# On-chip one-hot selection of the first edge tile's feature rows, and an on-chip spread of the attention weight row

A Trainium2 kernel in raw Bass, reviewed for correctness before it was run.

## The reference

~~~python
import numpy as np
import jax
import jax.numpy as jnp
def _softmax(x, axis=-1):
    return jax.nn.softmax(x, axis=axis)
def _gelu(x):
    return jax.nn.gelu(x, approximate=True)
def _silu(x):
    return jax.nn.silu(x)
def _sigmoid(x):
    return jax.nn.sigmoid(x)
def _layernorm(x, axis=-1, eps=1e-05):
    m = jnp.mean(x, axis=axis, keepdims=True)
    v = jnp.var(x, axis=axis, keepdims=True)
    return (x - m) / jnp.sqrt(v + eps)
def _scatter_add(tgt, idx, src, axis=0):
    return tgt.at[idx].add(src)
def _segment_sum(src, seg, n):
    return jax.ops.segment_sum(src, seg, n)
kernel_name = 'mk_gnn_preln_d2_gnn_r64_27f813'
def setup_inputs(seed: int=0):
    np.random.seed(seed)
    _w = jnp.asarray
    def _rec_inputs():
        import jax
        import jax.numpy as jnp
        _gk = jax.random.key(seed)
        x = -0.0003929 + 0.9999 * jax.random.normal(jax.random.fold_in(_gk, 1), (256, 1024), jnp.float32)
        _s = jax.random.randint(jax.random.fold_in(_gk, 2), (4096,), 0, 256, jnp.int32)
        _d = jax.random.randint(jax.random.fold_in(_gk, 3), (4096,), 0, 256, jnp.int32)
        _loop = jnp.arange(256, dtype=jnp.int32)
        src = jnp.concatenate([_s, _d, _loop])
        dst = jnp.concatenate([_d, _s, _loop])
        _o = jnp.argsort(dst, stable=True)
        src = src[_o]
        dst = dst[_o]
        edge_weight = -0.000130211 + 0.031236 * jax.random.normal(jax.random.fold_in(_gk, 13), (8448,), jnp.float32)
        return (x, src, dst, edge_weight)
    x, src, dst, edge_weight = _rec_inputs()
    def _L0_gnn_setup():
        import jax, jax.numpy as jnp
        import numpy as np
        NH, NO = (64, 192)
        N = NH + NO
        E_HH, E_OO, E_HO = (128, 640, 256)
        E = E_HH + E_OO + E_HO
        D = 1024
        key = jax.random.key(seed)
        ks = jax.random.split(key, 12)
        w = lambda k, s: jax.random.normal(k, s, jnp.float32) * 0.02
        return {'n_f': jax.random.normal(ks[0], (N, D), jnp.float32), 'W_hh': w(ks[1], (2 * D, D)), 'b_hh': jnp.zeros((D,), jnp.float32), 'W_oo': w(ks[2], (2 * D, D)), 'b_oo': jnp.zeros((D,), jnp.float32), 'W_ho': w(ks[3], (2 * D, D)), 'b_ho': jnp.zeros((D,), jnp.float32), 'W_a': w(ks[4], (D, 1)), 'b_a': jnp.zeros((1,), jnp.float32), 'W_hn': w(ks[5], (2 * D, D)), 'b_hn': jnp.zeros((D,), jnp.float32), 'W_on': w(ks[6], (2 * D, D)), 'b_on': jnp.zeros((D,), jnp.float32), 'edge_src': jax.random.randint(ks[7], (E,), 0, N, jnp.int32), 'edge_dst': jax.random.randint(ks[8], (E,), 0, N, jnp.int32)}
    _L0_gnn_all = _L0_gnn_setup()
    _L0_gnn_in = {k: v for k, v in _L0_gnn_all.items() if k in ('W_hh', 'b_hh', 'W_oo', 'b_oo', 'W_ho', 'b_ho', 'W_a', 'b_a', 'W_hn', 'b_hn', 'W_on', 'b_on')}
    del _L0_gnn_all
    def _L1_gnn_setup():
        import jax, jax.numpy as jnp
        import numpy as np
        INDIM = 1024
        OUTDIM = 1024
        NNZ = 1024
        N = 50000
        key = jax.random.key(seed)
        k1, k2, k3, k4, k5 = jax.random.split(key, 5)
        x = jax.random.normal(k1, (N, INDIM), dtype=jnp.float32)
        stdv = np.sqrt(6.0 / (INDIM + OUTDIM))
        nnz_weight = jax.random.uniform(k2, (NNZ,), dtype=jnp.float32, minval=-stdv, maxval=stdv)
        bias = jax.random.normal(k3, (OUTDIM,), dtype=jnp.float32) * 0.02
        row = jax.random.randint(k4, (NNZ,), 0, OUTDIM, dtype=jnp.int64)
        col = jax.random.randint(k5, (NNZ,), 0, INDIM, dtype=jnp.int64)
        edge_index = jnp.stack([row, col])
        return {'x': x, 'nnz_weight': nnz_weight, 'bias': bias, 'edge_index': edge_index}
    _L1_gnn_all = _L1_gnn_setup()
    _L1_gnn_in = {k: v for k, v in _L1_gnn_all.items() if k in ('bias',)}
    del _L1_gnn_all
    return {'x': x, 'src': src, 'dst': dst, 'edge_weight': edge_weight, 'L0_gnn_W_hh': _L0_gnn_in['W_hh'], 'L0_gnn_b_hh': _L0_gnn_in['b_hh'], 'L0_gnn_W_oo': _L0_gnn_in['W_oo'], 'L0_gnn_b_oo': _L0_gnn_in['b_oo'], 'L0_gnn_W_ho': _L0_gnn_in['W_ho'], 'L0_gnn_b_ho': _L0_gnn_in['b_ho'], 'L0_gnn_W_a': _L0_gnn_in['W_a'], 'L0_gnn_b_a': _L0_gnn_in['b_a'], 'L0_gnn_W_hn': _L0_gnn_in['W_hn'], 'L0_gnn_b_hn': _L0_gnn_in['b_hn'], 'L0_gnn_W_on': _L0_gnn_in['W_on'], 'L0_gnn_b_on': _L0_gnn_in['b_on'], 'L1_gnn_bias': _L1_gnn_in['bias']}
def reference(x, src, dst, edge_weight, L0_gnn_W_hh, L0_gnn_b_hh, L0_gnn_W_oo, L0_gnn_b_oo, L0_gnn_W_ho, L0_gnn_b_ho, L0_gnn_W_a, L0_gnn_b_a, L0_gnn_W_hn, L0_gnn_b_hn, L0_gnn_W_on, L0_gnn_b_on, L1_gnn_bias):
    import jax
    import jax.numpy as jnp
    def _L0_gnn_ref(n_f, W_hh, b_hh, W_oo, b_oo, W_ho, b_ho, W_a, b_a, W_hn, b_hn, W_on, b_on, edge_src, edge_dst):
        import jax, jax.numpy as jnp
        import numpy as np
        NH, NO = (64, 192)
        N = NH + NO
        E_HH, E_OO, E_HO = (128, 640, 256)
        E = E_HH + E_OO + E_HO
        D = 1024
        feat = jnp.concatenate([n_f[edge_src], n_f[edge_dst]], axis=1)
        e_hh = jax.nn.relu(feat[:E_HH] @ W_hh + b_hh)
        e_oo = jax.nn.relu(feat[E_HH:E_HH + E_OO] @ W_oo + b_oo)
        e_ho = jax.nn.relu(feat[E_HH + E_OO:] @ W_ho + b_ho)
        e_f = jnp.concatenate([e_hh, e_oo, e_ho], axis=0)
        logit = (e_f @ W_a + b_a)[:, 0]
        m = jax.lax.stop_gradient(jax.ops.segment_max(logit, edge_dst, num_segments=N))
        ex = jnp.exp(logit - m[edge_dst])
        den = jax.ops.segment_sum(ex, edge_dst, num_segments=N)
        alpha = ex / den[edge_dst]
        z_f = jax.ops.segment_sum(alpha[:, None] * n_f[edge_src], edge_dst, num_segments=N)
        nf2 = jnp.concatenate([n_f, z_f], axis=1)
        h_new = jax.nn.relu(nf2[:NH] @ W_hn + b_hn)
        o_new = jax.nn.relu(nf2[NH:] @ W_on + b_on)
        return jnp.concatenate([h_new, o_new], axis=0)
    def _L1_gnn_ref(x, nnz_weight, bias, edge_index):
        import jax, jax.numpy as jnp
        import numpy as np
        INDIM = 1024
        OUTDIM = 1024
        NNZ = 1024
        N = 50000
        row, col = (edge_index[0], edge_index[1])
        W = jnp.zeros((OUTDIM, INDIM), dtype=nnz_weight.dtype).at[row, col].add(nnz_weight)
        return x @ W.T + bias
    edge_index = jnp.stack([src, dst])
    h = jnp.maximum(_layernorm(x, axis=-1), 0.0)
    x = x + _L0_gnn_ref(h, L0_gnn_W_hh, L0_gnn_b_hh, L0_gnn_W_oo, L0_gnn_b_oo, L0_gnn_W_ho, L0_gnn_b_ho, L0_gnn_W_a, L0_gnn_b_a, L0_gnn_W_hn, L0_gnn_b_hn, L0_gnn_W_on, L0_gnn_b_on, src, dst)
    h = jnp.maximum(_layernorm(x, axis=-1), 0.0)
    x = x + _L1_gnn_ref(h, edge_weight, L1_gnn_bias, edge_index)
    return x
_drawn_inputs = setup_inputs
def setup_inputs(seed=0):
    import zlib
    import numpy as np
    out = dict(_drawn_inputs(seed))
    spreads = {'L0_gnn_b_hh': (0.0, 2.0),
     'L0_gnn_b_oo': (0.0, 2.0),
     'L0_gnn_b_ho': (0.0, 0.8),
     'L0_gnn_b_hn': (0.0, 0.1),
     'L0_gnn_b_on': (0.0, 0.1)}
    factors = {'L0_gnn_W_hh': 21.838,
     'L0_gnn_W_oo': 8.0,
     'L0_gnn_W_ho': 8.0,
     'L0_gnn_W_a': 8.0,
     'L1_gnn_bias': 2.968}
    for name, (base, spread) in spreads.items():
        noise = np.random.default_rng([zlib.crc32(name.encode()), seed]).standard_normal(out[name].shape)
        drawn = base * np.exp(spread * noise) if base else spread * noise
        out[name] = jnp.asarray(drawn.astype(out[name].dtype))
    for name, factor in factors.items():
        out[name] = (out[name] * factor).astype(out[name].dtype)
    return out
~~~

## The kernel before

This version passed the check below.

Parts that the change does not touch are left out, as marked.

~~~python
import concourse.bass as bass
from concourse import mybir
from contextlib import ExitStack
P = 128
N = 256
NT = N // P
D = 1024
KC = D // P
HALF = 512
E = 8448
ET = E // P
NH = 64
OO_TILES = 5
BEFORE_OO = 48
HO = list(range(1 + OO_TILES, ET))
OO = list(range(1, 1 + OO_TILES))
LOT = 3
HH_LOT = 6
FEW_LOT = 9
def lots():
    end = len(HO) - LOT
    parts = [HO[i:i + LOT] for i in range(0, BEFORE_OO, LOT)] + [OO[:LOT], OO[LOT:]]
# ... lines 23 to 25 left out
LOTS = lots()
NLOTS = len(LOTS)
EARLY = list(range(1 + OO_TILES))
ENTRY = [len(EARLY) + sum(map(len, LOTS[:g])) for g in range(NLOTS + 1)]
COUNTED = EARLY + [t for lot in LOTS for t in lot if t > OO_TILES]
NTH = {t: i for i, t in enumerate(COUNTED)}
LTH = {t: i for i, t in enumerate(t for lot in LOTS for t in lot)}
LAST_OO = [OO[-1] in lot for lot in LOTS].index(True)
GATHERED = [t for lot in LOTS for t in lot if t != 0]
PLACE = {t: i for i, t in enumerate(GATHERED)}
WPAIRS = 3
WSLOTS = 2 * WPAIRS
HALVES = 4
POOL_HIGHS = 1
WARM = 18
NP = 11
NQ = 8
RING = 9
WRING = 6
LRING = 6
SPLIT = 2 * KC
HH = 2 * KC
PLAIN = 3 * KC
JOBS = 4 * KC
PRE_HEAD = 4
PRE_GQ = 4
PRE_T = 2
PRE = PRE_HEAD + PRE_GQ + PRE_T
TOPS = SPLIT + HH - PRE + PLAIN
HH_ORDER = [10, 11, 12, 13, 4, 5, 6, 7, 2, 3, 14, 15, 8, 9, 0, 1]
HH_USED = {n: SPLIT + i + 1 for i, n in enumerate(HH_ORDER)}
assert sorted(HH_ORDER) == list(range(HH))
CHUNKS = TOPS + 2 * KC
PACE = [2, 1, 2, 1, 2] * 3 + [1, 1, 2, 2, 1]
JOBS_FROM = 3
JOBS_IN = [0] * JOBS_FROM + PACE + [0] * (NLOTS - JOBS_FROM - len(PACE))
LATE_TOP, LAST_TOP = 5, 6
FREED = len(GATHERED) - NP
LAST_SLOT = [(FREED + n) % NP for n in range(2 * (KC - LAST_TOP))]
ROWS_AT = FREED + len(LAST_SLOT)
ROW_SLOT = ROWS_AT % NP
HN_AT = ROWS_AT + NT
HN_IN_GP = 4
HN_SLOT = [(HN_AT + k) % NP for k in range(HN_IN_GP)]
BREP_AT = HN_AT + HN_IN_GP
BREP_SLOT = BREP_AT % NP
BIASES = 5
LOW0 = 32
NEG = -3.0e38
EPS = 1e-5
TAIL = (0, 1)
TURN, MORE_Q = BEFORE_OO + 1, 4
Q_PLACE = [i % NQ for i in range(TURN)]
Q_PLACE += [NQ + n if n < MORE_Q else (TURN - NQ + n - MORE_Q) % NQ
            for n in (i % (NQ + MORE_Q) for i in range(len(GATHERED) - TURN))]
Q_TURN = [Q_PLACE[:i].count(place) for i, place in enumerate(Q_PLACE)]
Q_LAST = [max(i for i, place in enumerate(Q_PLACE) if place == p) for p in range(NQ + MORE_Q)]
FREED_Q = Q_LAST[1]
assert Q_LAST[1] < Q_LAST[2] < Q_LAST[3] < len(GATHERED) - NQ
LATE_TILES, LAST_TILES, HN_TILES = 56, 61, 62
# ... lines 86 to 95 left out
def gnn_block(nc, x, edge_ids, edge_w, weights, bias_rows, w_a, b_a, l1_bias, out):
    f32, f32r, bf16, i32 = mybir.dt.float32, mybir.dt.float32r, mybir.dt.bfloat16, mybir.dt.int32
    ALU = mybir.AluOpType
    ACT = mybir.ActivationFunctionType
    AX = mybir.AxisListType
    h_rows = nc.dram_tensor("h_rows", (N, D), f32, kind="Internal").ap()
    p_ho = nc.dram_tensor("p_ho", (N, D), f32, kind="Internal").ap()
    q_ho = nc.dram_tensor("q_ho", (N, D), f32, kind="Internal").ap()
    p_oo = nc.dram_tensor("p_oo", (N, D), f32, kind="Internal").ap()
    q_oo = nc.dram_tensor("q_oo", (N, D), f32, kind="Internal").ap()
    by_tile = lambda t: t.rearrange("(a p) d -> p a d", p=P)
    ctx = ExitStack()
    with ctx:
        sb = lambda name, shape, dt: ctx.enter_context(nc.sbuf_tensor(name, shape, dt))
        pb = lambda name, shape, dt: ctx.enter_context(nc.psum_tensor(name, shape, dt))
        sem = lambda name: ctx.enter_context(nc.semaphore(name))
        def shared(*makes):
            with ExitStack() as part:
                return [part.enter_context(nc.sbuf_tensor(*m)) for m in makes]
# ... lines 115 to 117 left out
        T = sb("T", [P, 3, NT, D], f32)
        W = sb("W", [P, WSLOTS, D], f32)
        hT = sb("hT", [P, KC, N], f32)
        Wh, Wl, hTh, hTl = shared(("Wh", [P, HALVES, D], f32r), ("Wl", [P, HALVES, D], f32r),
                                  ("hTh", [P, KC, N], f32r), ("hTl", [P, KC, N], f32r))
        _, inv, off, Z, Ex, zT = shared(("gq_low", [P, 1, D], f32), ("inv", [P, NT, N], f32),
                                           ("off", [P, NT, N], f32), ("Z", [P, NT, N], f32), ("Ex", [P, NT, N], f32),
                                           ("zT", [P, KC, NH], f32))
        Gq = sb("Gq", [P, NQ, D], f32)
        RW = sb("RW", [P, WRING, 2, N], f32r)
        _, pre_l = shared(("rl_low", [P, D], f32), ("pre_l", [P, 2, D], f32))
        RL = sb("RL", [P, LRING, 2, N], f32r)
        xs, h = shared(("xs", [P, NT, D], f32), ("h", [P, NT, D], f32))
        _, hs = shared(("gp_low", [P, NP - 2, D], f32), ("hs", [P, 2, D], f32))
        Gp = sb("Gp", [P, NP, D], f32)
        top_w = [Gp[:, slot, :] for slot in LAST_SLOT]
        hn_pairs = [Gp[:, slot:slot + 2, :] for slot in HN_SLOT[::2]]
        hn_pairs += [W[:, s:s + 2, :] for s in [(TOPS + 2 * LAST_TOP + n) % WSLOTS for n in range(0, KC - HN_IN_GP, 2)]]
        hn_w = [pair[:, i, :] for pair in hn_pairs for i in range(2)]
        q_place = [Gq[:, n, :] for n in range(NQ)] + [T[:, n // 2, n % 2, :] for n in range(MORE_Q)]
        rows_h = Gp[:, ROW_SLOT:ROW_SLOT + NT, :]
        brep = Gp[:, BREP_SLOT, :]
        wa = sb("wa", [P, D], f32)
        biases = sb("biases", [LOW0 + 32, D], f32r)
        selr = sb("selr", [LOW0 + 32, BIASES], f32r)
        ids = sb("ids", [P, ET, 2], i32)
# ... lines 144 to 158 left out
        minus = sb("minus", [P, 1], f32)
        unit = sb("unit", [P, 1], f32)
        warm = sb("warm", [P, 1], f32)
        lg = sb("lg", [P, 2, LOT], f32)
        lgh = sb("lgh", [P, 2, LOT], f32r)
        lgl = sb("lgl", [P, 2, LOT], f32)
        ew = sb("ew", [P, ET], f32)
        brow, = shared(("brow", [LOW0 + 32, D], f32))
        few = sb("few", [P, 2, NT, N], f32)
        pre_f, = shared(("pre_f", [P, 3, D], f32))
        inv_few = sb("inv_few", [P, 2, NT, N], f32)
        L_few = sb("L_few", [P, 2, NT, N], f32)
        off_few = sb("off_few", [P, 2, NT, N], f32)
        mx = sb("mx", [P, 2, NT], f32)
        nm = sb("nm", [P, 2, NT], f32)
        ed = sb("ed", [P, NT], f32)
        fall = sb("fall", [P, NT], f32)
        ohd = sb("ohd", [P, RING, N], f32r)
        ohs = sb("ohs", [P, RING, N], f32r)
        A = sb("A", [P, NT, N], f32)
        den = sb("den", [P, NT], f32)
        pre_pairs = [pre_f[:, 1:3, :], pre_l[:, :, :]]
        pre_pairs += [Gq[:, HALVES + n:HALVES + n + 2, :] for n in range(0, PRE_GQ, 2)] + [T[:, 1, :, :]]
        pre = [pair[:, i, :] for pair in pre_pairs for i in range(2)]
        psG = pb("psG", [P, 4, HALF], f32)
        psB = pb("psB", [P, 2, HALF], f32)
        psA = pb("psA", [P, NT, N], f32)
        psW = pb("psW", [P, NT, N], f32)
        lower, upper = slice(0, NH), slice(NH, P)
        psC = psB[:, 0, :].rearrange("p (c n) -> p c n", n=N)
        psF = psB[:, 1, :].rearrange("p (c n) -> p c n", n=N)
        psS = psB[:, 0, N:N + 2 * 6]
        whole = lambda ps: ps[:, :, :].rearrange("p c n -> p (c n)")
        hT_banks = [psB[:, 0, :], psB[:, 1, :], whole(psA), whole(psW)]
        s_x = [[sem(f"x_in{t}{half}") for half in range(2)] for t in range(NT)]
        s_zero, s_hip, s_hd = sem("zero_made"), sem("first_w_high_made"), sem("h_last_half_made")
        s_ids, s_ew, s_wa, s_small = map(sem, ("ids_in", "ew_in", "wa_in", "small_in"))
        s_w0, s_w = sem("first_w_in"), [sem(f"w_in{i}") for i in range(WPAIRS)]
        s_pre = [sem(f"early_w_in{n}") for n in range(PRE // 2)]
        s_hi, s_lo, s_wused = sem("w_high_made"), sem("w_low_made"), sem("w_used")
        s_lb, s_const, s_eps, s_pool = sem("l1_bias_in"), sem("const_made"), sem("eps_made"), sem("pool_step")
        s_idf = sem("ids_as_float")
        s_hst, s_hg = sem("h_stored"), [sem("hsrc_in"), sem("hdst_in")]
        s_tab = [sem("p_ho_stored"), sem("q_ho_stored"), sem("p_oo_stored"), sem("q_oo_stored")]
        s_gp = [sem(f"p_rows{i}") for i in range(NP)]
        s_gq = [sem(f"q_rows{i}") for i in range(NQ + MORE_Q)]
        s_sum, s_used = sem("rows_added"), sem("rows_used")
        s_v = sem("vector_step")
        s_h, s_hT, s_hTc, s_hTl, s_hTf = sem("h_made"), sem("hT_made"), sem("hT_high"), sem("hT_low"), sem("hT_copied")
        s_hsT, s_hsTc = sem("hsT_made"), sem("hsT_copied")
        s_evac = sem("unit_copied")
        s_ewh, s_bh, s_bl = sem("weights_high"), sem("biases_high"), sem("biases_low")
        s_hhc = sem("first_kind_copied")
        s_hh, s_lgh, s_lgl = sem("hh_logit"), sem("logits_high"), sem("logits_low")
        s_ohs, s_ohd = sem("src_onehot"), sem("dst_onehot")
# ... lines 214 to 231 left out
        ALL_JOBS = SPLIT + HH + JOBS
        block = ctx.enter_context(nc.Block())
        @block.sync
        def _(sp):
# ... lines 236 to 242 left out
                return sp.dma_start(place.rearrange("p i d -> p (i d)"), weights[j * P:(j + 1) * P, :])
            def load(j):
                s = j % WPAIRS
                pair_in(W[:, 2 * s:2 * s + 2, :], j if 2 * j < SPLIT else j + PRE // 2).then_inc(s_w[s], 16)
            def load_pre(n):
                pair_in(pre_pairs[n], SPLIT // 2 + n).then_inc(s_pre[n], 16)
            sp.dma_start(ids[:, :, :], edge_ids).then_inc(s_ids, 16)
            sp.dma_start(W[:, 0, :], chunk_pair(0)[:, 0, :]).then_inc(s_w0, 16)
            sp.dma_start(W[:, 1, :], chunk_pair(0)[:, 1, :]).then_inc(s_w[0], 16)
            for j in range(1, WPAIRS):
                load(j)
            sp.dma_start(ew[:, :], edge_w).then_inc(s_ew, 16)
            sp.wait_ge(s_const, 1)
            for p0 in (0, LOW0):
                sp.dma_start(brow[p0:p0 + BIASES, :], bias_rows).then_inc(s_small, 16)
            sp.dma_start(bar[:, :], b_a.broadcast_to((P, 1))).then_inc(s_small, 16)
            sp.wait_ge(s_h, 3)
            sp.wait_ge(s_hd, 1)
            sp.dma_start(by_tile(h_rows), h[:, :, :]).then_inc(s_hst, 16)
            for j in range(WPAIRS, TOPS // 2 + LATE_TOP):
                if 2 * j - WSLOTS < SPLIT:
                    sp.wait_ge(s_lo, 2 * j - WSLOTS + 2)
                else:
                    sp.wait_ge(s_wused, uses_before(j))
                load(j)
                if j == WPAIRS:
                    load_pre(0)
                elif j == WPAIRS + 2:
                    load_pre(1)
                    sp.dma_start(wa[:, :], w_a.broadcast_to((P, D))).then_inc(s_wa, 16)
                elif j == SPLIT // 2:
                    load_pre((PRE_HEAD + PRE_GQ) // 2)
                elif j == SPLIT // 2 + 2:
                    for n in range(PRE_GQ // 2):
                        sp.wait_ge(s_wused, SPLIT - HALVES + 2 * n + 2)
                        load_pre(PRE_HEAD // 2 + n)
            def load_top(k):
                sp.wait_ge(s_wused, uses_before(TOPS // 2 + k))
                load(TOPS // 2 + k)
            def load_last(n):
                sp.wait_ge(s_used, FREED + n + 1)
                sp.dma_start(top_w[n], chunk_pair((TOPS + PRE) // 2 + LAST_TOP + n // 2)[:, n % 2, :]
# ... lines 285 to 296 left out
            sp.wait_ge(s_sum, HN_TILES)
            sp.wait_ge(s_hst, 16)
            sp.wait_ge(s_used, ROWS_AT + NT)
            sp.dma_start(rows_h, by_tile(h_rows)).then_inc(s_hr, 16)
            for j in range(KC // 2):
                load_hn(j)
            sp.wait_ge(s_used, BREP_AT + 1)
            sp.dma_start(brep, l1_bias.broadcast_to((P, D))).then_inc(s_lb, 16)
            sp.wait_ge(s_tab[2], 16)
            sp.wait_ge(s_sum, len(GATHERED))
            sp.dma_start(x1[:, 1, :], x[P:N, :]).then_inc(s_xlo, 16)
            sp.dma_start(x1[:, 0, 0:HALF], x[0:P, 0:HALF]).then_inc(s_xlo, 16)
            for rows, place_of in ((lower, upper), (upper, lower)):
                sp.dma_start(x1[place_of, 0, HALF:D], x[rows, HALF:D]).then_inc(s_xlo, 16)
            sp.wait_ge(s_ylo, 1)
            sp.dma_start(out[0:P, N:HALF], x1[:, 0, N:HALF]).then_inc(s_out, 16)
            for rows, place_of in ((lower, upper), (upper, lower)):
                sp.dma_start(out[rows, HALF:D], x1[place_of, 0, HALF:D]).then_inc(s_out, 16)
            sp.wait_ge(s_ylo, 2)
            sp.dma_start(out[P:N, N:D], x1[:, 1, N:D]).then_inc(s_out, 16)
# ... lines 317 to 321 left out
        def _(pool):
            nc.gpsimd.memset(epst[:, :], EPS).then_inc(s_eps, 1)
            nc.gpsimd.memset(zero[:, :], 0.0).then_inc(s_zero, 1)
            nc.gpsimd.memset(minus[:, :], -1.0)
            nc.gpsimd.memset(unit[:, :], 1.0)
            nc.gpsimd.memset(ident[:, :], 0.0).then_inc(s_pool, 1)
            nc.gpsimd.memset(sel[:, :], 0.0).then_inc(s_pool, 1)
            nc.gpsimd.memset(brow[:, :], 0.0).then_inc(s_pool, 1)
            nc.gpsimd.iota(iota[:, :], pattern=[[1, N]], base=0, channel_multiplier=0,
                           allow_small_or_imprecise_dtypes=True)
            pool.wait_ge(s_pool, 3)
            nc.gpsimd.affine_select(out=ident[:, :], in_=ident[:, :], compare_op=ALU.not_equal, fill=1.0, base=0,
                                    pattern=[[-1, P]], channel_multiplier=1)
            nc.gpsimd.affine_select(out=sel[:, :], in_=sel[:, :], compare_op=ALU.not_equal, fill=1.0, base=0,
                                    pattern=[[-1, BIASES]], channel_multiplier=1).then_inc(s_pool, 1)
            pool.wait_ge(s_pool, 4)
            nc.gpsimd.affine_select(out=sel[:, :], in_=sel[:, :], compare_op=ALU.not_equal, fill=1.0, base=-LOW0,
                                    pattern=[[-1, BIASES]], channel_multiplier=1).then_inc(s_const, 1)
            for q in range(POOL_HIGHS):
                pool.wait_ge(s_w[0] if q else s_w0, 16)
                nc.gpsimd.tensor_copy(Wh[:, q, :], W[:, q, :]).then_inc(s_hip, 1)
            pool.wait_ge(s_ids, 16)
            pool.wait_ge(s_hst, 16)
            for c in range(2):
                nc.gpsimd.indirect_dma_start(out=hs[:, c, :], out_offset=None, in_=h_rows,
                                             in_offset=bass.IndirectOffsetOnAxis(ap=ids[:, 0, c:c + 1], axis=0)
                                             ).then_inc(s_hg[c], 16)
            nc.gpsimd.tensor_copy(idf[:, :, :], ids[:, :, :]).then_inc(s_idf, 1)
            def p_rows(i):
                if i >= NP:
                    pool.wait_ge(s_used, i - NP + 1)
                elif i == 0:
                    pool.wait_ge(s_tab[0], 32)
                    pool.wait_ge(s_hT, 4)
                elif i == NP - 2:
                    pool.wait_ge(s_hsT, 4)
                t = GATHERED[i]
                if t == 1:
                    pool.wait_ge(s_tab[2], 16)
                nc.gpsimd.indirect_dma_start(out=Gp[:, i % NP, :], out_offset=None, in_=p_oo if t <= OO_TILES else p_ho,
                                             in_offset=bass.IndirectOffsetOnAxis(ap=ids[:, t, 0:1], axis=0)
                                             ).then_inc(s_gp[i % NP], 16)
            def q_rows(i):
                if Q_TURN[i]:
                    pool.wait_ge(s_sum, max(j for j in range(i) if Q_PLACE[j] == Q_PLACE[i]) + 1)
                elif i == 0:
                    pool.wait_ge(s_tab[1], 32)
                elif HALVES <= i < NQ:
                    pool.wait_ge(s_wused, HH_USED[PRE_HEAD + i - HALVES])
                t = GATHERED[i]
                if t == 1:
                    pool.wait_ge(s_tab[3], 16)
                nc.gpsimd.indirect_dma_start(out=q_place[Q_PLACE[i]], out_offset=None, in_=q_oo if t <= OO_TILES else q_ho,
                                             in_offset=bass.IndirectOffsetOnAxis(ap=ids[:, t, 1:2], axis=0)
# ... lines 376 to 389 left out
        def _(act):
# ... lines 391 to 395 left out
            def h_half(t, half):
                act.wait_ge(s_nb, t + 1)
                cols = slice(half * HALF, (half + 1) * HALF)
                nc.scalar.activation(h[:, t, cols], xs[:, t, cols], ACT.Relu, bias=nb[:, t:t + 1],
                                     scale=rs[:, t:t + 1]).then_inc(s_h, 1)
            spread(0)
            h_half(0, 0)
            spread(1)
            h_half(0, 1)
            h_half(1, 0)
            def high(q):
                act.wait_ge(s_w[q // 2 % WPAIRS], 16 * (q // WSLOTS + 1))
                if q >= HALVES:
                    act.wait_ge(s_wused, q - HALVES + 1)
                nc.scalar.copy(Wh[:, q % HALVES, :], W[:, q % WSLOTS, :]).then_inc(s_hi, 1)
            def highs(q0, q1):
                for q in range(q0, q1):
                    high(q)
            def evac_even(unit):
                if unit:
                    act.wait_ge(s_tab[0], 32)
                for t in range(NT):
                    if t == 0:
                        act.wait_ge(s_half, unit + 1)
                    else:
                        act.wait_ge(s_wused, (unit + 1) * KC)
                    nc.scalar.copy(T[:, 0, t, 0:HALF], psG[:, 2 * t, :]).then_inc(s_evac, 1)
                    act.wait_ge(s_evac, 2 * unit + t + 1)
                    act.wait_ge(s_evd, 2 * unit + t + 1)
                    act.dma_start(by_tile((p_ho, q_ho)[unit])[:, t, :], T[:, 0, t, :]).then_inc(s_tab[unit], 16)
            def evac(jobs, table):
                act.wait_ge(s_wused, jobs)
# ... lines 428 to 438 left out
                               ).then_inc(s_hTc, 1)
            highs(4, 6)
            for b in range(4):
                act.wait_ge(s_hTl, b + 1)
                nc.scalar.copy(hT[:, 2 * b:2 * b + 2, :], hT_banks[b].rearrange("p (k n) -> p k n", n=N)
                               ).then_inc(s_hTf, 1)
            act.wait_ge(s_ew, 16)
            nc.scalar.copy(ewh[:, :], ew[:, :]).then_inc(s_ewh, 1)
            act.wait_ge(s_small, 48)
            nc.scalar.copy(biases[:, :], brow[:, :]).then_inc(s_bh, 1)
            act.wait_ge(s_const, 1)
            nc.scalar.copy(selr[:, :], sel[:, :]).then_inc(s_bh, 1)
            highs(6, KC + 2)
            evac_even(0)
            highs(KC + 2, KC + 4)
            for r in range(4):
                highs(KC + 4 + r, KC + 5 + r)
                act.wait_ge(s_hsT, r + 1)
                nc.scalar.copy(hsT[:, r // 2, 4 * (r % 2):4 * (r % 2) + 4, :],
                               psB[:, r % 2, :].rearrange("p (k e) -> p k e", e=P)).then_inc(s_hsTc, 1)
            evac_even(1)
            for n, row in enumerate((2, 3, 2)):
                nc.scalar.copy(selk[:, n * NH:(n + 1) * NH], sel[:, row:row + 1].broadcast_to((LOW0 + 32, NH))
                               ).then_inc(s_selk, 1)
            def weight_products(first, tiles):
                for i, t in enumerate(tiles):
                    w = NTH[t]
                    act.wait_ge(s_ohs, first + i + 1)
                    if w >= WRING:
                        act.wait_ge(s_counted, w - WRING + 1)
                    for half, val in enumerate((ewh, ewl)):
                        last = nc.scalar.activation(RW[:, w % WRING, half, :], ohs[:, (first + i) % RING, :].bitcast(f32),
                                                    ACT.Copy, scale=val[:, t:t + 1].bitcast(f32))
                    last.then_inc(s_wprod, 1)
            def logit_product(g, i, half, val):
                n = LTH[LOTS[g][i]]
# ... lines 475 to 480 left out
            def logit_products(g):
# ... lines 482 to 484 left out
                else:
                    act.wait_ge(s_hh, 1)
                nc.scalar.copy(lgh[:, g % 2, 0:size], lg[:, g % 2, 0:size]).then_inc(s_lgh, 1)
                logit_product(g, 0, 0, lg)
                act.wait_ge(s_lgh, g + 1)
# ... lines 490 to 497 left out
            def guard_counts():
                act.wait_ge(s_counted, ET)
                act.wait_ge(s_sum, FREED_Q + 1)
                nc.scalar.activation(inv[:, :, :], psC, ACT.Relu, bias=minus[:, 0:1]).then_inc(s_cm, 1)
                nc.scalar.activation(off[:, :, :], psC, ACT.Relu, bias=unit[:, 0:1], scale=-1.0).then_inc(s_cm, 1)
                act.wait_ge(s_cm, 2)
                nc.scalar.activation(off[:, :, :], off[:, :, :], ACT.Identity, bias=bar[:, 0:1], scale=NEG).then_inc(s_cm, 1)
# ... lines 505 to 507 left out
            for kind, bank in enumerate((psF, psC)):
                act.wait_ge(s_fewc, kind + 1)
                nc.scalar.copy(few[:, kind, :, :], bank).then_inc(s_few, 1)
            weight_products(0, EARLY)
            lot_weights(0)
            done = 0
            for g in range(NLOTS):
# ... lines 515 to 521 left out
                if g == 1:
                    act.wait_ge(s_wused, SPLIT + HH)
                    for half in range(2):
                        nc.scalar.copy(T[:, 2, 0, half * HALF:(half + 1) * HALF], psG[:, half, :]).then_inc(s_hhc, 1)
                if g == HH_LOT or g == LAST_OO:
                    act.wait_ge(s_placed, LTH[LOTS[g][-1]] + 1)
                    nc.scalar.copy(L_few[:, g // LAST_OO, :, :], psF).then_inc(s_Lfew, 1)
                done += JOBS_IN[g]
                if g - LAST_OO == 1:
# ... lines 531 to 542 left out
            act.wait_ge(s_counted, ET)
            nc.scalar.copy(Wd[:, :, :], psW[:, :, :]).then_inc(s_Wd, 1)
            for c in range(NT):
                act.wait_ge(s_ed, c + 1)
                nc.scalar.activation(Ex[:, c, :], Z[:, c, :], ACT.Exp, bias=nm[:, 1, c:c + 1]).then_inc(s_ex, 1)
                nc.scalar.activation(fall[:, c:c + 1], ed[:, c:c + 1], ACT.Exp).then_inc(s_fall, 1)
                if c == 0:
                    act.wait_ge(s_AT, 1)
                    nc.scalar.copy(AT[:, :, 0:P], psB[:, 1, 0:N].rearrange("p (j n) -> p j n", n=P)).then_inc(s_ATc, 1)
            nc.scalar.activation(warm[:, :], epst[:, :], ACT.Sqrt)
            act.wait_ge(s_zT, 1)
            nc.scalar.copy(zT[:, :, :], whole(psW).rearrange("p (k n) -> p k n", n=NH)).then_inc(s_zTc, 1)
            for n, t in enumerate(TAIL):
                act.wait_ge(s_st2, n + 1)
# ... lines 557 to 566 left out
        def _(dve):
# ... lines 568 to 593 left out
            chain(nc.vector.tensor_scalar(h[:, 1, HALF:D], xs[:, 1, HALF:D], rs[:, 1:2], nb[:, 1:2], ALU.mult, ALU.add))
            nc.vector.tensor_scalar(h[:, 1, HALF:D], h[:, 1, HALF:D], 0.0, None, ALU.max).then_inc(s_hd, 1)
            def low(q):
                if q < POOL_HIGHS:
# ... lines 598 to 600 left out
                nc.vector.tensor_tensor(Wl[:, q % HALVES, :], W[:, q % WSLOTS, :], Wh[:, q % HALVES, :].bitcast(f32),
                                        ALU.subtract).then_inc(s_lo, 1)
            def h_low(b):
                dve.wait_ge(s_hTc, b + 1)
                nc.vector.tensor_tensor(hTl[:, 2 * b:2 * b + 2, :], hT_banks[b].rearrange("p (k n) -> p k n", n=N),
                                        hTh[:, 2 * b:2 * b + 2, :].bitcast(f32), ALU.subtract).then_inc(s_hTl, 1)
            for b in range(4):
                h_low(b)
# ... lines 609 to 613 left out
            nc.vector.tensor_tensor(biases[low_rows, :], brow[low_rows, :], biases[low_rows, :].bitcast(f32),
                                    ALU.subtract).then_inc(s_bl, 1)
            def evac_odd(unit):
                if unit:
                    dve.wait_ge(s_tab[0], 32)
                for t in range(NT):
                    if t == 0:
                        dve.wait_ge(s_half, unit + 1)
                    else:
                        dve.wait_ge(s_wused, (unit + 1) * KC)
                    nc.vector.tensor_copy(T[:, 0, t, HALF:D], psG[:, 2 * t + 1, :]).then_inc(s_evd, 1)
            for k in range(KC):
                if k == 2:
                    evac_odd(0)
                low(KC + k)
            dve.wait_ge(s_ewh, 1)
            chain(nc.vector.tensor_tensor(ewl[:, :], ew[:, :], ewh[:, :].bitcast(f32), ALU.subtract))
            dve.wait_ge(s_wa, 16)
            dve.wait_ge(s_small, 48)
            dve.wait_ge(s_const, 1)
            dve.wait_ge(s_idf, 1)
            def onehot(n, tile):
                if RING <= n < RING + len(EARLY):
                    dve.wait_ge(s_counted, n + 1 - RING)
                elif n >= RING:
                    dve.wait_ge(s_placed, n + 1 - RING - len(EARLY))
                nc.vector.tensor_scalar(ohs[:, n % RING, :], iota[:, :], idf[:, tile, 0:1], None, ALU.is_equal
                                        ).then_inc(s_ohs, 1)
                nc.vector.tensor_scalar(ohd[:, n % RING, :], iota[:, :], idf[:, tile, 1:2], None, ALU.is_equal
                                        ).then_inc(s_ohd, 1)
            def total(i):
                dve.wait_ge(s_gp[i % NP], 16 * (i // NP + 1))
                dve.wait_ge(s_gq[Q_PLACE[i]], 16 * (Q_TURN[i] + 1))
                nc.vector.tensor_tensor(Gp[:, i % NP, :], Gp[:, i % NP, :], q_place[Q_PLACE[i]], ALU.add).then_inc(s_sum, 1)
            def logit(i, col):
                dve.wait_ge(s_sum, i + 1)
# ... lines 650 to 690 left out
            def few_max():
                dve.wait_ge(s_Lfew, 2)
                chain(nc.vector.tensor_tensor(L_few[:, :, :, :], L_few[:, :, :, :], inv_few[:, :, :, :], ALU.mult))
                for c in range(NT):
                    last = mark(nc.vector.tensor_tensor_reduce(out=L_few[:, :, c, :], in0=L_few[:, :, c, :],
                                                               in1=off_few[:, :, c, :], scale=1.0, scalar=NEG, op0=ALU.add,
                                                               op1=ALU.max, accum_out=mx[:, 0, c:c + 1]))
                dve.wait_ge(s_v, last)
                nc.vector.tensor_scalar(nm[:, 0, :], mx[:, 0, :], -1.0, None, ALU.mult).then_inc(s_ef, 1)
            def few_sums():
                dve.wait_ge(s_exf, NT)
# ... lines 702 to 722 left out
            def exp_in(c):
# ... lines 724 to 727 left out
                nc.vector.tensor_scalar(nm[:, 1, c:c + 1], mx[:, 1, c:c + 1], -1.0, None, ALU.mult)
                nc.vector.tensor_tensor(ed[:, c:c + 1], mx[:, 0, c:c + 1], mx[:, 1, c:c + 1], ALU.subtract).then_inc(s_ed, 1)
            def alphas(c):
                dve.wait_ge(s_ex, c + 1)
# ... lines 732 to 749 left out
            dve.wait_ge(s_AT, 2)
            nc.vector.tensor_copy(AT[:, :, P:N], psB[:, 1, N:2 * N].rearrange("p (j n) -> p j n", n=P)).then_inc(s_ATd, 1)
            dve.wait_ge(s_xlo, 16 * 4)
            def new_rows(t, half):
# ... lines 754 to 779 left out
            for n, t in enumerate(TAIL):
                dve.wait_ge(s_y, n + 1)
                nc.vector.tensor_tensor(x1[:, t, 0:N], x1[:, t, 0:N], (psW, psA)[t][:, 0, :], ALU.add).then_inc(s_o, 1)
        @block.tensor
        def _(pe):
# ... lines 785 to 788 left out
            for t in range(NT):
                for b in range(4):
                    if t == NT - 1 and b == 2:
                        pe.wait_ge(s_hd, 1)
                    elif b % 2 == 0:
                        pe.wait_ge(s_h, 2 * t + b // 2 + 1)
                    for i in range(2):
                        k = 2 * b + i
                        last = nc.tensor.transpose(hT_banks[b][:, (2 * i + t) * P:(2 * i + t + 1) * P],
                                                   h[:, t, k * P:(k + 1) * P], ident[:, :])
                    if t == NT - 1:
                        last.then_inc(s_hT, 1)
            def clear(bank):
                nc.tensor.matmul(bank, zero[:, 0:P], zero[:, :], start=True, stop=False, skip_group_check=True)
            def free(bank, unit):
                if unit < 2:
                    pe.wait_ge(s_evd if bank % 2 else s_evac, 2 * unit + bank // 2 + 1)
                else:
                    pe.wait_ge(s_evac, 4 * unit - 4 + bank + 1)
            def bias(row, rows, bank, unit):
                for half in range(2):
                    free(bank + half, unit)
# ... lines 811 to 833 left out
                    for half in range(2):
                        ins = nc.tensor.matmul(psG[:, 2 * t + half, :], lhs[:, k, cols],
                                               rhs[:, s, half * HALF:(half + 1) * HALF],
                                               start=not opened and k == 0 and n == 0,
                                               stop=k == KC - 1 and n == 2, skip_group_check=True)
                    if k == KC - 1 and (t, n) == (0, 2):
                        ins.then_inc(s_half, 1)
                ins.then_inc(s_wused, 1)
            for k in range(KC):
                split_chunk(k, k, False)
                if k == 4:
                    pe.wait_ge(s_hTf, 4)
                    clear(whole(psW))
                    clear(whole(psA))
            pe.wait_ge(s_bl, 1)
            pe.wait_ge(s_bh, 2)
            for k in range(KC):
                split_chunk(KC + k, k, True)
                r = k
                if r < 4:
                    if r % 2 == 0:
                        pe.wait_ge(s_hg[r // 2], 16)
                    if r >= 2:
                        pe.wait_ge(s_hsTc, r - 1)
                    for q in range(4):
                        kk = 4 * (r % 2) + q
                        last = nc.tensor.transpose(psB[:, r % 2, q * P:(q + 1) * P],
                                                   hs[:, r // 2, kk * P:(kk + 1) * P], ident[:, :])
                    last.then_inc(s_hsT, 1)
            def chunk_in(q):
                pe.wait_ge(s_w[q // 2 % WPAIRS], 16 * (q // WSLOTS + 1))
            def place(maps, bank, slot):
                for c in range(NT):
                    for m in maps:
                        ins = nc.tensor.matmul(bank[:, c, :], ohd[:, slot, c * P:(c + 1) * P], m,
                                               start=False, stop=False, skip_group_check=True)
                return ins
            def count(first, tiles):
                for i, t in enumerate(tiles):
                    slot, w = (first + i) % RING, NTH[t]
                    pe.wait_ge(s_ohs, first + i + 1)
                    pe.wait_ge(s_ohd, first + i + 1)
# ... lines 876 to 880 left out
                    pe.wait_ge(s_wprod, w + 1)
                    place([RW[:, w % WRING, half, :] for half in range(2)], psW, slot).then_inc(s_counted, 1)
            def early_counts():
                clear(psB[:, 1, :])
                clear(psB[:, 0, :])
                pe.wait_ge(s_ohs, len(EARLY))
                pe.wait_ge(s_ohd, len(EARLY))
                for n, t in enumerate(EARLY):
                    last = place([ohs[:, n % RING, :]], psF if t == 0 else psC, n % RING)
                    if t in (0, OO[-1]):
                        last.then_inc(s_fewc, 1)
            def lot_count(g):
                if g < NLOTS and LOTS[g][0] > OO_TILES:
                    count(ENTRY[g], LOTS[g])
            def lot_place(g):
                for i, t in enumerate(LOTS[g]):
# ... lines 897 to 905 left out
                    place([RL[:, n % LRING, half, :] for half in range(2)], bank, (ENTRY[g] + i) % RING
                          ).then_inc(s_placed, 1)
            pe.wait_ge(s_hsTc, 4)
            early_counts()
            bias(1, everyone, 0, 1)
            for step, n in enumerate(HH_ORDER):
# ... lines 912 to 918 left out
                for half in range(2):
                    last = nc.tensor.matmul(psG[:, half, :], hsT[:, c, k, :], rows[:, half * HALF:(half + 1) * HALF],
                                            start=False, stop=step == HH - 1, skip_group_check=True)
                last.then_inc(s_wused, 1)
                if 1 <= step <= len(EARLY):
                    count(step - 1, EARLY[step - 1:step])
# ... lines 925 to 930 left out
            def job(j):
                u, k = divmod(j, KC)
                if u < 3:
# ... lines 934 to 943 left out
                    for t in range(NT):
                        for half in range(2):
                            if u > 1 and k == 0:
                                free(2 * t + half, 1 + u)
                            last = nc.tensor.matmul(psG[:, 2 * t + half, :], hT[:, k, t * P:(t + 1) * P],
                                                    W[:, s, half * HALF:(half + 1) * HALF],
                                                    start=u != 1 and k == 0, stop=k == KC - 1, skip_group_check=True)
                    last.then_inc(s_wused, 1)
                    return
                q = TOPS + 2 * k
# ... lines 954 to 1077 left out
def kernel(**inputs):
# ... lines 1079 to 1082 left out
    D_ = 1024
# ... lines 1084 to 1100 left out
    aps = [nc.dram_tensor(k, v.shape, mybir.dt.from_np(v.dtype), kind="ExternalInput").ap() for k, v in arrays.items()]
    out = nc.dram_tensor("out", a["x"].shape, mybir.dt.float32, kind="ExternalOutput").ap()
# ... lines 1103 to 1105 left out
~~~

## The change

The first edge tile's source and destination rows no longer go through DRAM and an indirect gather. The normalised rows are split into high and low f32r parts. The tile's ids are spread over the partitions by a matmul and compared with node numbers, and the resulting one-hot maps multiply the rows to give `hsT` directly. The attention row `w_a` is loaded once on a single partition and spread to all 128 by a ones-column matmul, which replaces a broadcast DMA in the middle of the weight stream. The new buffers, except `node`, borrow space from tensors that are needed only later.

~~~diff
--- before.py
+++ after.py
@@ -39,8 +39,9 @@
 POOL_HIGHS = 1
 WARM = 18
 NP = 11
 NQ = 8
+H_PLACE = NP - 2 * NT
 RING = 9
 WRING = 6
 LRING = 6
 SPLIT = 2 * KC
@@ -127,9 +128,9 @@
         RW = sb("RW", [P, WRING, 2, N], f32r)
         _, pre_l = shared(("rl_low", [P, D], f32), ("pre_l", [P, 2, D], f32))
         RL = sb("RL", [P, LRING, 2, N], f32r)
         xs, h = shared(("xs", [P, NT, D], f32), ("h", [P, NT, D], f32))
-        _, hs = shared(("gp_low", [P, NP - 2, D], f32), ("hs", [P, 2, D], f32))
+        _, hh_h, hh_l = shared(("gp_low", [P, H_PLACE, D], f32), ("hh_h", [P, NT, D], f32r), ("hh_l", [P, NT, D], f32r))
         Gp = sb("Gp", [P, NP, D], f32)
         top_w = [Gp[:, slot, :] for slot in LAST_SLOT]
         hn_pairs = [Gp[:, slot:slot + 2, :] for slot in HN_SLOT[::2]]
         hn_pairs += [W[:, s:s + 2, :] for s in [(TOPS + 2 * LAST_TOP + n) % WSLOTS for n in range(0, KC - HN_IN_GP, 2)]]
@@ -167,16 +168,19 @@
         few = sb("few", [P, 2, NT, N], f32)
         pre_f, = shared(("pre_f", [P, 3, D], f32))
         inv_few = sb("inv_few", [P, 2, NT, N], f32)
         L_few = sb("L_few", [P, 2, NT, N], f32)
+        war, = shared(("war", [1, D], f32))
         off_few = sb("off_few", [P, 2, NT, N], f32)
         mx = sb("mx", [P, 2, NT], f32)
         nm = sb("nm", [P, 2, NT], f32)
         ed = sb("ed", [P, NT], f32)
         fall = sb("fall", [P, NT], f32)
         ohd = sb("ohd", [P, RING, N], f32r)
         ohs = sb("ohs", [P, RING, N], f32r)
+        hots, = shared(("hots", [P, NT, 2 * P], f32r))
         A = sb("A", [P, NT, N], f32)
+        node = sb("node", [P, NT], f32)
         den = sb("den", [P, NT], f32)
         pre_pairs = [pre_f[:, 1:3, :], pre_l[:, :, :]]
         pre_pairs += [Gq[:, HALVES + n:HALVES + n + 2, :] for n in range(0, PRE_GQ, 2)] + [T[:, 1, :, :]]
         pre = [pair[:, i, :] for pair in pre_pairs for i in range(2)]
@@ -197,9 +201,11 @@
         s_pre = [sem(f"early_w_in{n}") for n in range(PRE // 2)]
         s_hi, s_lo, s_wused = sem("w_high_made"), sem("w_low_made"), sem("w_used")
         s_lb, s_const, s_eps, s_pool = sem("l1_bias_in"), sem("const_made"), sem("eps_made"), sem("pool_step")
         s_idf = sem("ids_as_float")
-        s_hst, s_hg = sem("h_stored"), [sem("hsrc_in"), sem("hdst_in")]
+        s_hst, s_hhh, s_hhl = sem("h_stored"), sem("h_rows_high"), sem("h_rows_low")
+        s_idb, s_hot = sem("first_ids_spread"), sem("first_hots_made")
+        s_wab, s_wac = sem("wa_spread"), sem("wa_copied")
         s_tab = [sem("p_ho_stored"), sem("q_ho_stored"), sem("p_oo_stored"), sem("q_oo_stored")]
         s_gp = [sem(f"p_rows{i}") for i in range(NP)]
         s_gq = [sem(f"q_rows{i}") for i in range(NQ + MORE_Q)]
         s_sum, s_used = sem("rows_added"), sem("rows_used")
@@ -251,8 +257,9 @@
             sp.dma_start(W[:, 1, :], chunk_pair(0)[:, 1, :]).then_inc(s_w[0], 16)
             for j in range(1, WPAIRS):
                 load(j)
             sp.dma_start(ew[:, :], edge_w).then_inc(s_ew, 16)
+            sp.dma_start(war[:, :], w_a).then_inc(s_wa, 16)
             sp.wait_ge(s_const, 1)
             for p0 in (0, LOW0):
                 sp.dma_start(brow[p0:p0 + BIASES, :], bias_rows).then_inc(s_small, 16)
             sp.dma_start(bar[:, :], b_a.broadcast_to((P, 1))).then_inc(s_small, 16)
@@ -268,9 +275,8 @@
                 if j == WPAIRS:
                     load_pre(0)
                 elif j == WPAIRS + 2:
                     load_pre(1)
-                    sp.dma_start(wa[:, :], w_a.broadcast_to((P, D))).then_inc(s_wa, 16)
                 elif j == SPLIT // 2:
                     load_pre((PRE_HEAD + PRE_GQ) // 2)
                 elif j == SPLIT // 2 + 2:
                     for n in range(PRE_GQ // 2):
@@ -339,22 +345,22 @@
                                     pattern=[[-1, BIASES]], channel_multiplier=1).then_inc(s_const, 1)
             for q in range(POOL_HIGHS):
                 pool.wait_ge(s_w[0] if q else s_w0, 16)
                 nc.gpsimd.tensor_copy(Wh[:, q, :], W[:, q, :]).then_inc(s_hip, 1)
+            nc.gpsimd.iota(node[:, :], pattern=[[P, NT]], base=0, channel_multiplier=1,
+                           allow_small_or_imprecise_dtypes=True)
             pool.wait_ge(s_ids, 16)
-            pool.wait_ge(s_hst, 16)
-            for c in range(2):
-                nc.gpsimd.indirect_dma_start(out=hs[:, c, :], out_offset=None, in_=h_rows,
-                                             in_offset=bass.IndirectOffsetOnAxis(ap=ids[:, 0, c:c + 1], axis=0)
-                                             ).then_inc(s_hg[c], 16)
             nc.gpsimd.tensor_copy(idf[:, :, :], ids[:, :, :]).then_inc(s_idf, 1)
             def p_rows(i):
                 if i >= NP:
                     pool.wait_ge(s_used, i - NP + 1)
                 elif i == 0:
                     pool.wait_ge(s_tab[0], 32)
                     pool.wait_ge(s_hT, 4)
-                elif i == NP - 2:
+                elif i == NT:
+                    pool.wait_ge(s_hst, 16)
+                    pool.wait_ge(s_hhl, NT)
+                elif i == H_PLACE:
                     pool.wait_ge(s_hsT, 4)
                 t = GATHERED[i]
                 if t == 1:
                     pool.wait_ge(s_tab[2], 16)
@@ -447,16 +453,27 @@
             act.wait_ge(s_small, 48)
             nc.scalar.copy(biases[:, :], brow[:, :]).then_inc(s_bh, 1)
             act.wait_ge(s_const, 1)
             nc.scalar.copy(selr[:, :], sel[:, :]).then_inc(s_bh, 1)
-            highs(6, KC + 2)
+            def rows_high(t):
+                nc.scalar.copy(hh_h[:, t, :], h[:, t, :]).then_inc(s_hhh, 1)
+            highs(6, KC)
+            act.wait_ge(s_wab, 1)
+            for half, bank in enumerate((psA, psW)):
+                nc.scalar.copy(wa[:, half * HALF:(half + 1) * HALF], whole(bank)).then_inc(s_wac, 1)
+            act.wait_ge(s_h, 3)
+            act.wait_ge(s_hd, 1)
+            rows_high(0)
+            high(KC)
+            rows_high(1)
+            high(KC + 1)
             evac_even(0)
             highs(KC + 2, KC + 4)
             for r in range(4):
                 highs(KC + 4 + r, KC + 5 + r)
                 act.wait_ge(s_hsT, r + 1)
-                nc.scalar.copy(hsT[:, r // 2, 4 * (r % 2):4 * (r % 2) + 4, :],
-                               psB[:, r % 2, :].rearrange("p (k e) -> p k e", e=P)).then_inc(s_hsTc, 1)
+                nc.scalar.copy(hsT[:, :, 2 * r:2 * r + 2, :].rearrange("p c k e -> p k c e"),
+                               psB[:, r % 2, :].rearrange("p (k c e) -> p k c e", c=2, e=P)).then_inc(s_hsTc, 1)
             evac_even(1)
             for n, row in enumerate((2, 3, 2)):
                 nc.scalar.copy(selk[:, n * NH:(n + 1) * NH], sel[:, row:row + 1].broadcast_to((LOW0 + 32, NH))
                                ).then_inc(s_selk, 1)
@@ -625,11 +642,20 @@
             for k in range(KC):
                 if k == 2:
                     evac_odd(0)
                 low(KC + k)
+                if k == 0:
+                    dve.wait_ge(s_idb, 1)
+                    for t in range(NT):
+                        nc.vector.tensor_scalar(hots[:, t, :], psB[:, 0, 0:2 * P], node[:, t:t + 1], None, ALU.is_equal
+                                                ).then_inc(s_hot, 1)
+                if k < NT:
+                    dve.wait_ge(s_hhh, k + 1)
+                    nc.vector.tensor_tensor(hh_l[:, k, :], h[:, k, :], hh_h[:, k, :].bitcast(f32), ALU.subtract
+                                            ).then_inc(s_hhl, 1)
             dve.wait_ge(s_ewh, 1)
             chain(nc.vector.tensor_tensor(ewl[:, :], ew[:, :], ewh[:, :].bitcast(f32), ALU.subtract))
-            dve.wait_ge(s_wa, 16)
+            dve.wait_ge(s_wac, 2)
             dve.wait_ge(s_small, 48)
             dve.wait_ge(s_const, 1)
             dve.wait_ge(s_idf, 1)
             def onehot(n, tile):
@@ -842,25 +868,41 @@
             for k in range(KC):
                 split_chunk(k, k, False)
                 if k == 4:
                     pe.wait_ge(s_hTf, 4)
-                    clear(whole(psW))
-                    clear(whole(psA))
+                    pe.wait_ge(s_idf, 1)
+                    for c in range(2):
+                        last = nc.tensor.matmul(psB[:, 0, c * P:(c + 1) * P], idf[:, 0, c:c + 1].broadcast_to((P, P)),
+                                                ident[:, :], start=True, stop=True, skip_group_check=True)
+                    last.then_inc(s_idb, 1)
+                    pe.wait_ge(s_wa, 16)
+                    for half, bank in enumerate((psA, psW)):
+                        last = nc.tensor.matmul(whole(bank), unit[0:1, 0:1].broadcast_to((1, P)),
+                                                war[0:1, half * HALF:(half + 1) * HALF], start=True, stop=True,
+                                                skip_group_check=True)
+                    last.then_inc(s_wab, 1)
             pe.wait_ge(s_bl, 1)
             pe.wait_ge(s_bh, 2)
             for k in range(KC):
                 split_chunk(KC + k, k, True)
                 r = k
                 if r < 4:
-                    if r % 2 == 0:
-                        pe.wait_ge(s_hg[r // 2], 16)
-                    if r >= 2:
+                    if r == 0:
+                        pe.wait_ge(s_hhl, NT)
+                        pe.wait_ge(s_hot, NT)
+                    elif r >= 2:
                         pe.wait_ge(s_hsTc, r - 1)
-                    for q in range(4):
-                        kk = 4 * (r % 2) + q
-                        last = nc.tensor.transpose(psB[:, r % 2, q * P:(q + 1) * P],
-                                                   hs[:, r // 2, kk * P:(kk + 1) * P], ident[:, :])
+                    terms = [(t, part) for t in range(NT) for part in (hh_h, hh_l)]
+                    for kk in (2 * r, 2 * r + 1):
+                        for n, (t, part) in enumerate(terms):
+                            last = nc.tensor.matmul(psB[:, r % 2, kk % 2 * N:(kk % 2 + 1) * N],
+                                                    part[:, t, kk * P:(kk + 1) * P], hots[:, t, :],
+                                                    start=n == 0, stop=n == len(terms) - 1, skip_group_check=True)
                     last.then_inc(s_hsT, 1)
+                elif r == 4:
+                    pe.wait_ge(s_wac, 2)
+                    clear(whole(psW))
+                    clear(whole(psA))
             def chunk_in(q):
                 pe.wait_ge(s_w[q // 2 % WPAIRS], 16 * (q // WSLOTS + 1))
             def place(maps, bank, slot):
                 for c in range(NT):
~~~

## The check

The check is the build for the chip, then a run in the instruction-level simulator with its race detector on. The run must end, and the outputs must be finite and agree with the reference within bounds. The ways it can end:

A. it passes
B. a data race: two accesses to the same memory (SBUF, PSUM or DRAM) that nothing orders, a PSUM bank conflict among them
C. a semaphore race: a wait that different increments can meet, or an increment or clear that is not ordered with a wait and can change what the wait sees
D. deadlock or hang: instructions wait on each other for ever, whether the build finds the cycle, the simulator stops, or the run times out
E. NaN or inf turns up in an output or on the way
F. wrong values: finite, but they differ from the reference by more than the check allows
G. a read of memory that was never written or still holds another tile's data, or an access out of bounds
H. the build refuses the kernel: no space, an operand or instruction that the hardware rules do not allow, or a check of the builder such as low-precision accumulation
I. the chip stops the program with an error

## The review, before the run

The new buffers all borrow space except `node`, so the overlays come first. `shared` allocates and frees at once, so the next `sb` starts at the same address.

**`hh_h`, `hh_l` in `Gp`: safe.**
- `H_PLACE` is 11 - 4 = 7, so `hh_h` is slots 7–8, `hh_l` is slots 9–10, and `h` is slots 2–3.
- `p_rows(2)` waits for `s_hst` 16 and `s_hhl` 2. That covers the store, the ACT copies (through `s_hhh`) and the DVE subtractions.
- `p_rows(7)` waits for `s_hsT` 4, after PE's last read of slots 7–10.

**`hots` in `A`: safe.** Both take 2 KiB per partition. `hots` is last read before `s_hsT` 4, and the alpha work on `A` comes far later.

**`war` in `off_few`: the least trusted place.**
- `pre_f` is `[P, 3, D]`, 12 KiB per partition, allocated and freed just before `inv_few`. `inv_few`, `L_few` and `off_few` are 2·2·256 floats each, 4 KiB.
- So `pre_f[:, 0]` is `inv_few`, `pre_f[:, 1]` is `L_few` and `pre_f[:, 2]` is `off_few`. `war`, allocated after `L_few`, is partition 0 of `pre_f[:, 2]`.
- `pre_pairs[0]` is `pre_f[:, 1:3, :]`, so `load_pre(0)` writes over `war`.
- SP issues it at `j == WPAIRS`, after `s_h` 3, `s_hd` 1 and `s_wait` arithmetic of 2·3 - 6 + 2 on `s_lo`, that is `s_lo` 2: two weight chunks split.
- PE reads `war` only after `split_chunk(4, ...)`, behind `s_hTf`, `s_idf` and `pe.wait_ge(s_wa, 16)`. Nothing makes SP wait for `s_wab`, and PE does not wait for `s_pre[0]` before this read.
- The DMA write and the PE read are therefore unordered. The `war` DMA and the `load_pre(0)` DMA are unordered too, since SP never waits on `s_wa`; the Trainium skill's DMA page says the same queue does not order two DMAs.
- By timing, `load_pre(0)` should land before chunk 4 is finished. `wa` would then hold a row of early edge weights and the logits would be wrong. The race detector should object first.
- The old code loaded `wa` into its own tensor and had no such overlap. The later writers of `off_few` are harmless to `war`, as they follow PE's later counts.

**PSUM.**
- `psB[:, 0]` is written after `s_hTf` 4, when the `hT` copies are done. DVE reads it after `s_idb`, and PE rewrites it after `s_hot` 2. Safe.
- `psA` and `psW` hold the spread `wa`. ACT copies them after `s_wab`, and the clears at `r == 4` wait for `s_wac` 2. Safe.
- Each `psB` bank holds two accumulation groups. The first is complete before the second's `start`, so clearing the bits loses nothing.

**Semaphores and cycles.**
- `s_hhh`, `s_hhl`, `s_hot` and `s_wac` each reach 2, `s_wab` and `s_idb` reach 1, and `s_wa` reaches 16, as waited.
- PE's wait for `s_hhl` 2 after chunk 8 needs DVE past `low(9)`, so ACT past `high(9)`, which needs `s_wused` 6. Chunk 8 comes later than that, so there is no cycle.
- ACT's `s_wab` wait follows `highs(6, KC)`, which need at most `s_wused` 4. PE gives `s_wab` after chunk 4. Safe.

**Layout and numerics.**
- `node[p, t]` is p + 128t. The id matmul gives `idf[j, c]` on every partition, so `hots` columns are `(c e)`.
- The `psB` view `(k c e)` matches the permuted `hsT` slice with two `k` per round. Safe.
- The high and low parts keep the rows close to fp32, and the one-hots are exact.
- `node` is ordered before DVE by Pool's `s_idf` step and PE's `s_idb`.

**Build.** Only `node` adds real space, a few bytes per partition. Zero-step stationary operands are a small doubt.

Chances: A 4, B 86, C 1, D 1, E 1, F 4, G 1, H 2, I 0.

Forecast: B.

## The result

The version failed with a data race.

~~~text
RaceCondition: Single-core race (core 0)
WRITE(pre_f) without proper synchronization with prior op WRITE(war) that updates wa_in to 16, but this WRITE only waited on wa_in >= 0. Both are SDMA packets (numbered per (queue, engine) ring, over the whole run, in the order their producers registered them): prior is packets on HWDGE queue of SP (qSPDynamicHW) engines 0 (#10 on engine 0); current is packets on HWDGE queue of SP (qSPDynamicHW) engines 0,1,2,3,4,5,6,7,8,9,10,11,12,13,14,15 (#16 on engine 0): same ring (engine 0), but no packet from #10 up to (not including) #16 carries DMB or WB, and a bit on the later packet itself orders no [cut]
Prior Instruction I-62 :  SP DMACopy out=[dt.float32@war_set:[[1024, 1], [1, 1024]]] in=[dt.float32@w_a_set:[[1024, 1], [1, 1024]]] queue=qSPDynamicHW mode=Copy oob_is_err=True cce_op=AluOpType.bypass single_packet=False ant_dge_precooked=True  update:S[wa_in]+=16
Current Instruction I-72 :  SP DMACopy out=[dt.float32@pre_f_set+1024:[[3072, 128], [1, 2048]]] in=[dt.float32@weights_set+2097152:[[2048, 128], [1, 2048]]] queue=qSPDynamicHW mode=Copy oob_is_err=True cce_op=AluOpType.bypass single_packet=False ant_dge_precooked=True  update:S[early_w_in0]+=16
~~~

## The repair

A later version passed the same check. Against the failing version:

~~~diff
--- before.py
+++ after.py
@@ -161,21 +161,21 @@
         unit = sb("unit", [P, 1], f32)
         warm = sb("warm", [P, 1], f32)
         lg = sb("lg", [P, 2, LOT], f32)
         lgh = sb("lgh", [P, 2, LOT], f32r)
         lgl = sb("lgl", [P, 2, LOT], f32)
         ew = sb("ew", [P, ET], f32)
         brow, = shared(("brow", [LOW0 + 32, D], f32))
         few = sb("few", [P, 2, NT, N], f32)
         pre_f, = shared(("pre_f", [P, 3, D], f32))
+        war, = shared(("war", [1, D], f32))
         inv_few = sb("inv_few", [P, 2, NT, N], f32)
         L_few = sb("L_few", [P, 2, NT, N], f32)
-        war, = shared(("war", [1, D], f32))
         off_few = sb("off_few", [P, 2, NT, N], f32)
         mx = sb("mx", [P, 2, NT], f32)
         nm = sb("nm", [P, 2, NT], f32)
         ed = sb("ed", [P, NT], f32)
         fall = sb("fall", [P, NT], f32)
         ohd = sb("ohd", [P, RING, N], f32r)
         ohs = sb("ohs", [P, RING, N], f32r)
         hots, = shared(("hots", [P, NT, 2 * P], f32r))
         A = sb("A", [P, NT, N], f32)
~~~

## Why

The cause is a placement of bytes, and the lines involved are few. `shared` opens an allocation and closes it at once, so the next `sb` begins at the same address. `pre_f, = shared(("pre_f", [P, 3, D], f32))` therefore starts where `inv_few` starts.

Counted in floats per partition, `inv_few` is 2·2·256 = 1024, and `L_few` is 1024. `inv_few` covers offsets 0–1023 of `pre_f`, `L_few` covers 1024–2047, and `off_few` starts at 2048. The change puts `war, = shared(("war", [1, D], f32))` after `L_few`, so `war` is partition 0, offsets 2048–3071. That is `pre_f[0, 2, :]`.

`pre_pairs = [pre_f[:, 1:3, :], pre_l[:, :, :]]` uses slices 1 and 2 of `pre_f`, offsets 1024–3071. The tool prints this destination as `pre_f_set+1024:[[3072, 128], [1, 2048]]`. The two overlap in all 1024 floats of `war`.

The order of events on SP is as follows.

1. SP issues `sp.dma_start(war[:, :], w_a).then_inc(s_wa, 16)`, the tool's I-62.
2. SP waits for `s_const`, `s_h` and `s_hd`, and, at `j == WPAIRS`, for `s_lo` at 2·3 - 6 + 2 = 2. None of the printed waits between them is on `s_wa`.
3. SP calls `load_pre(0)`, which is I-72. Its source offset 2097152 is 1024·2048, that is pair 8 = `SPLIT // 2`.

The second write therefore only waited on `wa_in >= 0`. Both DMAs use the SP queue, and the message says that no packet between them on engine 0 carries a barrier. Sharing the queue does not order the two writes.

A second conflict lies behind the first. PE reads `war` only after `split_chunk(4, ...)`, behind `s_hTf` 4, `s_idf` and `s_wa`. No printed wait makes `load_pre(0)` wait for that read. Making SP wait for `s_wa` 16 before `load_pre(0)` would order the two writes and leave this read open (not run).

The repair moves the `war` line to just after `pre_f`, before `inv_few`. `war` then takes offsets 0–1023 of partition 0, which is `pre_f[0, 0, :]`. The printed `pre_pairs` never uses slice 0, so the early weights and the attention row have no byte in common. This cures both conflicts by removing the overlap; it does not hide them from the detector. `off_few` keeps its address, because `war` never held space beyond its own line.

`war` now shares bytes with `inv_few`. The writers of `inv_few` are in lines left out. The repaired version passed with the race detector on, so in that run their order against PE's read of `war` drew no objection.

The rest of the change has no part in the fault: the row split in `hh_h` and `hh_l`, the one-hot maps in `hots`, `node`, the PSUM use and the new waits all stand unchanged in the repaired version.

What the evidence does not settle is whether the PE read in the failing version would have been reported as well, and what `wa` would have held. Only one message is shown.

## On a chip

The fault would probably do harm on a chip: `load_pre(0)` can be issued, and probably is, before PE reads `war`, so the spread `wa` could hold values from `weights` and the logits could be wrong with no error raised. That rests on the order of waits in the code and on the Trainium skill's page "DMA: Bandwidth & Descriptors", by which the order a kernel author has between the writes of two DMAs of one queue is a wait on the first one's completion semaphore. No chip run is shown.

## The review in hindsight

The forecast was right, and the step that decided it was working out the overlay in floats: "`war`, allocated after `L_few`, is partition 0 of `pre_f[:, 2]`", followed by the slice `1:3` in `pre_pairs`. The review also named the pair of writes that the tool reported, with the reason that SP does not wait on `s_wa` between them.

Two flaws are real. The phrase "`s_wait` arithmetic of 2·3 - 6 + 2 on `s_lo`" names a semaphore that appears nowhere in the printed code; the value 2 on `s_lo` is right. The remark that later writers of `off_few` are harmless was stated as a finding, although those writers stand in lines that are left out.

The review put the PE read against the early weights first and the two DMA writes second. The detector met the pair of writes first. The letter is the same for both.

## What to carry to other kernels

When a short-lived buffer borrows space under later tensors, compute its offset and compare it with every other borrower of that space, not only with the tensor declared next. Here two borrowers overlapped each other. Two DMAs issued in turn on one queue that write the same bytes need a wait that proves the first one complete, such as one on its completion semaphore. If another engine reads the bytes in between, that wait is not enough. Here moving one buffer to a slice that `pre_pairs` leaves unused removed both conflicts; the users of the new place have to be checked in the same way.
